# A change to a kernel

A Trainium2 kernel in Tile. Each change is traced through the code before it is run; then its result is given, and at the end why.

## The inputs

From the reference program:

~~~python
kernel_name = 'mk_adaln_d2_jaxref_r4_b434e5'
~~~

The reference program's inputs, by name, type and shape:

~~~text
L0_attn_hidden_states: float32 [4, 1024, 256]
L0_attn_Wq: float32 [256, 256]
L0_attn_Wk_down: float32 [64, 256]
L0_attn_Wv_down: float32 [64, 256]
L0_attn_q_to_latent: float32 [16, 16, 64]
L0_attn_v_up: float32 [16, 64, 16]
L0_attn_Wout: float32 [256, 256]
L0_ffn_Wr: float32 [256, 16]
L0_ffn_br: float32 [16]
L0_ffn_W1: float32 [16, 256, 256]
L0_ffn_b1: float32 [16, 256]
L0_ffn_g1: float32 [16, 256]
L0_ffn_be1: float32 [16, 256]
L0_ffn_W2: float32 [16, 256, 256]
L0_ffn_b2: float32 [16, 256]
L0_c: float32 [4, 256]
L0_wmod: float32 [256, 1536]
L1_attn_w_qkv: float32 [768, 256]
L1_attn_w_proj: float32 [256, 256]
L1_attn_b_proj: float32 [256]
L1_attn_w_dwc: float32 [256, 3]
L1_attn_b_dwc: float32 [256]
L1_ffn_router_w: float32 [256, 8]
L1_ffn_router_b: float32 [8]
L1_ffn_expert_w: float32 [8, 256, 256]
L1_ffn_expert_b: float32 [8, 256]
L1_c: float32 [4, 256]
L1_wmod: float32 [256, 1536]
~~~

## The kernel

This version passes the check below. Parts that the changes do not touch are left out, as marked.

~~~python
from contextlib import ExitStack
import concourse.bass as bass
import concourse.tile as tile
from concourse import mybir
from concourse.masks import make_identity
from concourse._compat import with_exitstack
F32 = mybir.dt.float32
I32 = mybir.dt.int32
AF = mybir.ActivationFunctionType
ALU = mybir.AluOpType
AX = mybir.AxisListType
PSUM = bass.MemoryType.PSUM
P = 128
B, N, C = 4, 1024, 256
NT = N // P
CC = C // P
H, D, L = 16, 16, 64
NG = 4
E0, E1 = 16, 8
# ... lines 20 to 26 stand in the diff
    def __init__(self):
        self.tasks, self.riders = [], []
        self.over = 0
    def step(self, pieces=1, rides=1):
        pieces -= self.over
        while pieces > 0 and self.tasks:
            done = next(self.tasks[0], None)
            if done is None:
                self.tasks.pop(0)
            else:
                pieces -= done
        self.over = max(-pieces, 0)
        for _ in range(rides):
            if self.riders and next(self.riders[0], self) is self:
                self.riders.pop(0)
    def finish_tasks(self):
        while self.tasks:
            self.step(rides=0)
    def drain(self):
        while self.tasks or self.riders:
            self.step()
def bcast(ap, axis, n):
    shape = list(ap.shape)
    shape.insert(axis, n)
    return ap.unsqueeze(axis).to_broadcast(shape)
def rsqrt(nc, pool, out, var, n, eps):
    half = pool.tile([P, n], F32, tag="rs_half", name="rs_half")
# ... lines 54 to 70 stand in the diff
    mv = work.tile([P, NT, 2], F32, tag="ln_mv", name="ln_mv")
    rstd = work.tile([P, NT], F32, tag="ln_rstd", name="ln_rstd")
    for t in range(NT):
        nc.vector.bn_stats(st[:, t, :], k.x[b][:, t, :])
        nc.vector.bn_aggr(mv[:, t, :], st[:, t, :])
# ... lines 76 to 80 left out
def layer_norm_T(k, b, hT, layer, psum, psum_tag):
    for _ in layer_norm_steps(k, b, hT, layer, psum, psum_tag):
        pass
def layer_norm_steps(k, b, hT, layer, psum, psum_tag):
    nc, pool = k.nc, k.work
    mv, rstd = k.statistics.pop((layer, b), None) or (yield from row_statistics(k, pool, b))
# ... lines 87 to 89 left out
    def normalised(q):
        if k.xn is not None:
# ... lines 92 to 94 left out
        for i in range(4):
            t = 4 * q + i
            if k.scalar_norm:
                nc.scalar.activation(
                    xn[:, i, :], k.x[b][:, t, :], AF.Identity,
                    bias=nmr[:, t : t + 1], scale=rstd[:, t : t + 1],
# ... lines 101 to 109 left out
    for q in range(2):
        for cc in range(CC):
            ps = psum.tile([P, 512], F32, tag=psum_tag, name="ps_lnT")
            for i in range(4):
                nc.tensor.transpose(
                    ps[:, i * P : (i + 1) * P], xn[:, i, cc * P : (cc + 1) * P], k.ident
                )
            scale = k.modT[layer][:, 2 + cc, b : b + 1]
            shift = k.modT[layer][:, cc, b : b + 1]
            dst = hT[:, cc, q * 512 : (q + 1) * 512]
            if cc == 0 and not k.scalar_norm:
                nc.vector.tensor_scalar(dst, ps, scale, shift, ALU.mult, ALU.add)
            else:
                nc.scalar.activation(dst, ps, AF.Identity, bias=shift, scale=scale)
# ... lines 124 to 126 left out
def setup_mod(k, layer, psum, tiles):
    nc = k.nc
    w, r, sign, mag = tiles
    pr = psum.tile([P, 512], F32, name="ps_rows")
    for cc in range(CC):
        for i in range(3):
            nc.tensor.matmul(
                pr[32 * i : 32 * i + 32, :], lhsT=k.sc[:, layer, cc], rhs=w[i][:, cc],
# ... lines 135 to 146 stand in the diff
            nc.vector.tensor_scalar(r[rows, scale], r[rows, scale], 1.0, None, ALU.add)
        if gate is not None:
            g = r[rows, gate]
            nc.vector.tensor_scalar(sign[rows], g, 0.0, 2.0, ALU.is_ge, ALU.mult)
            nc.vector.scalar_tensor_tensor(mag[rows], g, -1.0, g, ALU.mult, ALU.max)
            nc.vector.tensor_scalar(mag[rows], mag[rows], 0.25, None, ALU.max)
            nc.vector.scalar_tensor_tensor(g, sign[rows], -1.0, mag[rows], ALU.add, ALU.mult)
        nc.sync.dma_start(k.rows[layer][:, 16 * p : 16 * p + 512], r[rows])
SHIFT, SCALE, GATE = range(3)
def spread_rows(k, pool, layer, part, which, name, b0=0, nb=B):
    t = pool.tile([P, nb, C], F32, tag=name, name=name, bufs=1)
    lo = (3 * which + part) * C
    k.nc.sync.dma_start(t, bcast(k.rows[layer][b0 : b0 + nb, lo : lo + C], 0, P))
    return t
def add_gated(k, b, t, n, value, gate):
    nc = k.nc
    nc.gpsimd.tensor_tensor(value, value, bcast(gate, 1, n), ALU.mult)
    xs = k.x[b][:, t : t + n, :]
    nc.gpsimd.tensor_tensor(xs, xs, value, ALU.add)
# ... lines 166 to 180 left out
SUM_LO, SUM_HI = 2.0**-80, 2.0**40
def attention0(ctx, k, a, after_batch=lambda b: None):
    nc = k.nc
    k.scalar_norm = False
    wp = ctx.enter_context(k.tc.tile_pool(name="a0_w", bufs=1, reuse_waits="tile"))
# ... lines 186 to 196 left out
    hT = wp.tile([P, CC, N], F32, tag="hT", name="hT")
    vs[0] = wp.tile([P, NT, H, 32], F32, tag="v0", name="v0")
    k.work = work = ctx.enter_context(k.tc.tile_pool(name="a0_work", bufs=2, reuse_waits="tile"))
    ps_s = ctx.enter_context(k.tc.tile_pool(name="a0_ps_s", bufs=3, space=PSUM, reuse_waits="tile"))
    ps_o = ctx.enter_context(k.tc.tile_pool(name="a0_ps_o", bufs=1, space=PSUM, reuse_waits="tile"))
    ps_m = ctx.enter_context(k.tc.tile_pool(name="a0_ps_m", bufs=1, space=PSUM, reuse_waits="tile"))
    class Spread:
        early, turn = True, 0
        def tile(self, shape, dtype, tag=None, name=None):
            self.turn += 1
            if self.early and self.turn % 4:
                full = ps_s.tile([P, 2, 512], dtype, tag="s", name=name)[:, 0, :]
            else:
                full = ps_m.tile([P, 512], dtype, tag="m", name=name)
            size = 1
            for n in shape[1:]:
                size *= n
            full = full[: shape[0], :size]
            if len(shape) == 2:
                return full
            names = "abc"[: len(shape) - 1]
            return full.rearrange(
                f"p ({' '.join(names)}) -> p {' '.join(names)}", **dict(zip(names, shape[1:]))
            )
# ... lines 221 to 223 left out
    for dst, name in ((wkd, "wkd"), (q2l, "q2l"), (wvd, "wvd"), (vup, "vup"), (wq, "wq"), (wo, "wo")):
# ... lines 225 to 234 left out
    for cc in range(CC):
        ps = misc.tile([P, 2, C], F32, name="ps_wkv")
# ... lines 237 to 250 left out
    recs = k.recs
# ... lines 252 to 303 left out
        for ps in pair:
# ... lines 305 to 315 left out
    def finish(b, g, o, qc, po, onT):
        turned = work.tile([P, 16, 32], F32, tag="turned", name="turned")
        nc.vector.transpose(turned.rearrange("p n d -> p (n d)"), po)
        rec = recs[:, 8 * b + 4 * g + 2 * o + qc].rearrange("p i j -> p (i j)")
# ... lines 320 to 325 left out
    def project(b, onT):
        wg = work.tile([P, CC, C], F32, tag="wg", name="wg", bufs=1)
        nc.vector.tensor_tensor(wg, wo, bcast(gates.pop(b), 1, CC), ALU.mult)
        for t in range(0, NT, 2):
# ... lines 330 to 336 left out
            xs = k.x[b][:, t : t + 2, :]
# ... lines 338 to 342 left out
    around = k.around.tasks
    def sums():
        for b in range(B):
            on = ons[b % 2]
            for g in range(2):
                for o in range(2):
                    for qc, pieces in enumerate(SUMS):
# ... lines 350 to 360 left out
                        finish(b, g, o, qc, po, on)
            projects.append(project(b, on))
            around.append(projects[-1])
            after_batch(b)
    k.misc = misc
    around.append(prepare(0, 0))
    k.around.finish_tasks()
    setup_mod(k, 1, misc, mod)
    misc.early = False
    with k.tc.manual_schedule(engines={mybir.EngineType.Pool}):
        summing = sums()
        wanted = next(summing)
        for n, (b, g, o, u) in enumerate(units):
            if n == 8:
                k.clear_rows()
            if (o, u) == (0, 0):
                while (b, g) not in ready:
                    k.around.step(rides=0)
                coming = (b, 1) if g == 0 else (b + 1, 0)
                if coming[0] < B:
                    around.insert(0, prepare(*coming))
            while wanted is not None and wanted <= n - 2:
                wanted = next(summing, None)
            exps[b, g, o, u] = scores(b, g, o, u)
            k.around.step(2 if b in (1, 2) and n % 4 == 3 else 1)
        misc.early = True
        for _ in summing:
            pass
        while projects[-1] in around:
# ... lines 390 to 399 stand in the diff
    flag = pool.tile([1, 1], I32, tag="flag", name="flag")
    nc.gpsimd.memset(ones, 1.0)
    good = pool.tile([P, 1], F32, tag="good", name="good")
    nc.vector.tensor_reduce(good, k.good, AX.X, ALU.add)
    ps = psum.tile([1, 1], F32, tag="m", name="ps_good")
    nc.tensor.matmul(ps, lhsT=good, rhs=ones, start=True, stop=True)
    assert not k.fits
    whole = 3 * B * N * H + SORTS * P
    nc.vector.tensor_scalar(flag, ps, float(whole) - 0.5, None, ALU.is_lt)
# ... lines 409 to 412 left out
def attention0_general(ctx, k, a):
    nc = k.nc
    k.xn, k.scalar_norm = None, False
    wp = ctx.enter_context(k.tc.tile_pool(name="a0_w", bufs=1, reuse_waits="tile"))
    k.work = work = ctx.enter_context(k.tc.tile_pool(name="a0_work", bufs=2, reuse_waits="tile"))
    ps_s = ctx.enter_context(k.tc.tile_pool(name="a0_ps_s", bufs=2, space=PSUM, reuse_waits="tile"))
    ps_t = ctx.enter_context(k.tc.tile_pool(name="a0_ps_t", bufs=2, space=PSUM, reuse_waits="tile"))
    ps_o = ctx.enter_context(k.tc.tile_pool(name="a0_ps_o", bufs=2, space=PSUM, reuse_waits="tile"))
# ... lines 421 to 426 left out
    for dst, name in ((wkd, "wkd"), (q2l, "q2lp"), (wq, "wqp"), (wvd, "wvd"), (vup, "vup"), (wo, "wo")):
        nc.scalar.dma_start(dst, a[name])
    gate = spread_rows(k, wp, 0, GATE, 0, "gate_a0")
    wk = wp.tile([P, CC, NG * P], F32, tag="wk", name="wk")
    wv = wp.tile([P, CC, C], F32, tag="wv", name="wv")
    for cc in range(CC):
        ps = ps_o.tile([P, 512], F32, tag="o", name="ps_wk")
        nc.tensor.matmul(ps, lhsT=wkd[:, cc * P : (cc + 1) * P], rhs=q2l, start=True, stop=True)
        nc.vector.tensor_copy(wk[:, cc, :], ps)
        ps = ps_o.tile([P, 512], F32, tag="o", name="ps_wv")
# ... lines 437 to 461 left out
    def prepare(b, g):
        if g == 0:
            hT = batch["hT"] = work.tile([P, CC, N], F32, tag="hT", name="hT", bufs=1)
# ... lines 465 to 478 left out
        hT = batch["hT"]
# ... lines 480 to 482 left out
        for dst, w in ((qT, wq), (kT, wk)):
# ... lines 484 to 528 left out
    def attend(b, g, on):
# ... lines 530 to 555 left out
        for qc in range(2):
# ... lines 557 to 567 left out
            pt = ps_o.tile([P, 4, 4, 32], F32, tag="o", name="ps_oT")
# ... lines 569 to 572 left out
            rec = work.tile([P, 4, 4], F32, tag="rec", name="rec")
# ... lines 574 to 579 left out
    def project(b, on):
        for t in range(0, NT, 2):
            pt = ps_o.tile([P, 2, CC, P], F32, tag="o", name="ps_onT")
# ... lines 583 to 602 left out
    for n, (b, g) in enumerate(groups):
        if g == 0:
            on = work.tile([P, NT, C], F32, tag="on", name="on", bufs=1)
        coming = prepare(*groups[n + 1]) if n + 1 < len(groups) else iter(())
# ... lines 607 to 618 left out
    at = pool.tile([P, nt, ne], F32, tag=f"at_{name}", name=f"at_{name}")
# ... lines 620 to 633 left out
def route_logits(k, hT, wr, br, ne, work, logits):
    nc = k.nc
    ps = k.misc.tile([P, P], F32, tag="m", name="ps_route")
    for cc in range(CC):
# ... lines 638 to 642 left out
    turned = work.tile([P, P], F32, tag="turned", name="turned", bufs=1)
    nc.vector.tensor_copy(turned, ps)
    yield 1
    pt = k.misc.tile([P, 4, 32], F32, tag="m", name="ps_logits")
# ... lines 647 to 661 left out
PARTS = ((0, 1), (2,), (3,))
HB = 2
HT = HB * NT
# ... lines 665 to 674 left out
        self.tiles, self.most = held_tiles(k, nt * P * ns, ne), most_tiles(nt * P * ns, ne)
        self.before = pool.tile([P, P], F32, tag="before", name="before")
# ... lines 677 to 699 left out
        other.nt, other.tiles, other.most = nt, held_tiles(self.k, rows, self.ne), most_tiles(rows, self.ne)
# ... lines 701 to 710 left out
        ps = k.misc.tile([P, 2, nt, ne], F32, tag="m", name="ps_rank")
# ... lines 712 to 744 left out
        at = pool.tile([P, nt, ne], F32, tag="at_second", name="at")
# ... lines 746 to 796 left out
class Rows:
    def __init__(self, k, tiles, name):
        self.k, self.tiles = k, tiles
# ... lines 800 to 804 left out
    def part(self, tiles):
        return self.ap[tiles[0] * P : (tiles[-1] + 1) * P, :].rearrange("(t p) c -> p t c", p=P)
    def load(self, dst, tiles):
        i = self.k.nc.sync.dma_start(dst, self.part(tiles)).ins
# ... lines 809 to 814 left out
def routed_rows(k, work, b, statistics, scale, shift, wr, br, ne, logits, scalar):
    nc = k.nc
    mv, rstd = statistics
    if scalar:
        nc.vector.scalar_tensor_tensor(mv[:, :, 0], mv[:, :, 0], -1.0, rstd, ALU.mult, ALU.mult)
    def normalised(q):
        h = work.tile([P, 4, C], F32, tag="h", name="h")
        for i in range(4):
            t = 4 * q + i
            if scalar:
                k.pin(nc.scalar.activation(
                    h[:, i], k.x[b][:, t], AF.Identity, bias=mv[:, t, 0:1], scale=rstd[:, t : t + 1]
                ))
                continue
            k.pin(nc.vector.scalar_tensor_tensor(
                h[:, i], k.x[b][:, t], mv[:, t, 0:1], scale, ALU.subtract, ALU.mult
            ))
            nc.vector.scalar_tensor_tensor(
                h[:, i], h[:, i], rstd[:, t : t + 1], shift, ALU.mult, ALU.add
            )
            if i % 2:
# ... lines 836 to 841 stand in the diff
        nc.sync.dma_start(k.rows_in[b].part(range(4 * q, 4 * q + 4)), h)
        return h
    h = yield from normalised(0)
    for q in range(2):
        hT = work.tile([P, CC, 512], F32, tag="hT", name="hT", bufs=1)
        for cc in range(CC):
            ps = k.misc.tile([P, 512], F32, tag="m", name="ps_lnT")
            for i in range(4):
# ... lines 850 to 856 stand in the diff
                yield 1
        yield from route_logits(k, hT, wr, br, ne, work, logits[:, 4 * q : 4 * q + 4])
class Experts0:
    def __init__(self, k, a):
        self.k, self.a = k, a
# ... lines 862 to 865 left out
        keep = self.keep = self.kept.enter_context(
            k.tc.tile_pool(name="f0_keep", bufs=2, reuse_waits="tile")
        )
        rt = self.rt = self.routing.enter_context(
            k.tc.tile_pool(name="f0_route", bufs=1, reuse_waits="tile")
        )
        self.work = self.routing.enter_context(
            k.tc.tile_pool(name="f0_rows", bufs=2, reuse_waits="tile")
        )
        self.wr, self.br = load_router(k, rt, a["wr"], a["br"], E0)
        self.g1 = rt.tile([E0, C], F32, tag="g1", name="g1")
        self.be1 = rt.tile([E0, C], F32, tag="be1", name="be1")
        nc.sync.dma_start(self.g1, a["g1"])
        nc.sync.dma_start(self.be1, a["be1"])
        self.sorting = Sorting(k, rt, E0, 2, HT)
    def rows(self, b, scalar):
        k, rt = self.k, self.rt
        hf, i = divmod(b, HB)
        if i == 0:
            self.scale, self.shift = (
# ... lines 886 to 889 left out
        statistics = yield from row_statistics(k, self.work, b)
# ... lines 891 to 894 left out
    def sort(self, hf):
        k, rt, keep, sorting, logits = self.k, self.rt, self.keep, self.sorting, self.logits
# ... lines 897 to 910 left out
        pt = k.misc.tile([P, 2, CC, sorting.tiles], F32, tag="m", name="ps_gain")
# ... lines 912 to 920 left out
        part = keep.tile([P, 2, HT], F32, tag="part", name="part")
# ... lines 922 to 932 left out
    def send(self, hf, index):
# ... lines 934 to 939 left out
        coming = [fetch(0), fetch(2)]
# ... lines 941 to 948 left out
    def run(self, early):
# ... lines 950 to 952 left out
        with k.tc.using_default_side("right"):
            wp = stack.enter_context(k.tc.tile_pool(name="f0_w", bufs=1, reuse_waits="tile"))
# ... lines 955 to 971 left out
        def fetch(hf, tiles):
            xss = []
            for i in range(0, len(tiles), 2):
                xs = rows.pop(0)
# ... lines 976 to 980 left out
        def arrive(tiles, xss):
            xTs = []
            for i, xs in zip(range(0, len(tiles), 2), xss):
# ... lines 984 to 992 left out
                xT = work.tile([P, 2, CC, P], F32, tag="xT", name="xT", bufs=3)
# ... lines 994 to 1036 left out
        def turned(hf, tiles, at, h):
            gain = self.state[hf][2]
            n = len(tiles)
            acts = []
            for i in range(0, n, 2):
                m = min(2, n - i)
                pt = ps_t.tile([P, 2, CC, P], F32, tag="t", name="ps_hT")
                for j in range(m):
                    for cc in range(CC):
                        tr = nc.tensor.transpose(
                            pt[:, j, cc], h[:, i + j, cc * P : (cc + 1) * P], k.ident
                        )
                        if j == cc == 0:
                            k.pin(tr)
                act = work.tile([P, 2, CC, P], F32, tag="act", name="act")
                for j in range(m):
                    for cc in range(CC):
                        t = tiles[i + j]
                        o = nc.scalar.activation(
                            act[:, j, cc], pt[:, j, cc], AF.Gelu,
                            bias=gain[:, 1, cc, t : t + 1], scale=gain[:, 0, cc, t : t + 1],
                        )
                        if j == cc == 0:
                            k.pin(o)
                acts.append(act)
            return acts
        def output(hf, tiles, at, acts):
            n = len(tiles)
            for i in range(0, n, 2):
                m = min(2, n - i)
                po = ps_o.tile([P, 2, C], F32, tag="o", name="ps_y")
                for j in range(m):
                    for cc in range(CC):
                        mm = nc.tensor.matmul(
                            po[:, j], lhsT=acts[i // 2][:, j, cc], rhs=w2[:, cc, bass.ds(at[i + j], C)],
                            start=cc == 0, stop=cc == CC - 1,
                        )
                        if j == cc == 0:
                            k.pin(mm)
# ... lines 1076 to 1081 left out
                nc.sync.dma_start(k.results0[hf].part(tiles[i : i + m]), y[:, :m])
                k.around.step(rides=1 + i // 2)
        if not early:
            k.around.tasks += [self.rows(0, True), self.rows(1, True), self.sort(0)]
            k.around.drain()
            k.around.tasks += [self.rows(2, True), self.rows(3, True), self.sort(1)]
            k.around.drain()
        groups = [
            (hf, list(range(g, min(g + GT, sorting.tiles))))
            for hf in range(B // HB)
            for g in range(0, sorting.tiles, GT)
        ]
        most = len(groups) // (B // HB)
        def second_half():
            k.around.drain()
            self.routing.close()
            self.back = self.kept.enter_context(
# ... lines 1099 to 1111 stand in the diff
        waiting = []
# ... lines 1113 to 1122 stand in the diff
                second_half()
            if n + 2 < len(groups):
                coming.append(fetch(*groups[n + 2]))
            normalised(*now)
            waiting.append((hf, *now[:3]))
            if last:
                output(*last[:3], acts)
            if n == most + 1:
# ... lines 1131 to 1137 stand in the diff
        k.awaited = self.combine(1)
        k.around.tasks.append(k.awaited)
        stack.close()
    def next_statistics(self, b):
        self.k.statistics[1, b] = yield from row_statistics(self.k, self.back, b)
    def combine(self, hf):
        k, work = self.k, self.back
        nc = k.nc
        index, _, _, part = self.state[hf]
        coming = []
        def fetch(n):
            ys = work.tile([P, 2, C], F32, tag="ys", name="ys", bufs=7)
            coming.append(ys)
            for s in range(2):
                self.sorting.gather(ys[:, s], k.results0[hf], index[:, s, n : n + 1])
# ... lines 1153 to 1155 left out
        for n in range(HT):
# ... lines 1157 to 1159 left out
            ys = coming.pop(0)
            k.pin(nc.scalar.activation(
                out[:, j], ys[:, 0], AF.Identity, scale=part[:, 0, n : n + 1]
            ))
            k.pin(nc.vector.scalar_tensor_tensor(
                out[:, j], ys[:, 1], part[:, 1, n : n + 1], out[:, j], ALU.mult, ALU.add
            ))
            if j == 3:
                b, t = HB * hf + n // NT, n % NT - 3
                xs = k.x[b][:, t : t + 4]
# ... lines 1170 to 1177 left out
def attention1(ctx, k, a, after_batch=lambda b: None):
    nc = k.nc
    k.xn, k.scalar_norm = None, True
    wp = ctx.enter_context(k.tc.tile_pool(name="a1_w", bufs=1, reuse_waits="tile"))
    k.work = work = ctx.enter_context(k.tc.tile_pool(name="a1_work", bufs=2, reuse_waits="tile"))
    ps_p = ctx.enter_context(k.tc.tile_pool(name="a1_ps_p", bufs=3, space=PSUM, reuse_waits="tile"))
    ps_m = ctx.enter_context(k.tc.tile_pool(name="a1_ps_m", bufs=3, space=PSUM, reuse_waits="tile"))
    ps_k = ctx.enter_context(k.tc.tile_pool(name="a1_ps_k", bufs=1, space=PSUM, reuse_waits="tile"))
    HC = H // CC
# ... lines 1187 to 1196 left out
    gate = spread_rows(k, wp, 1, GATE, 0, "gate_a1")
    nc.vector.tensor_scalar(dw[:, :, 1], dw[:, :, 1], 1.0, None, ALU.add)
    same = wp.tile([P, P], F32, tag="same", name="same")
    nc.gpsimd.memset(same, 1.0)
    nc.gpsimd.affine_select(
        out=same, in_=same, compare_op=ALU.is_ge, fill=0.0,
        base=0, pattern=[[-D, P // D], [0, D]], channel_multiplier=1,
    )
    nc.gpsimd.affine_select(
        out=same, in_=same, compare_op=ALU.is_ge, fill=0.0,
        base=D - 1, pattern=[[D, P // D], [0, D]], channel_multiplier=-1,
# ... lines 1208 to 1214 stand in the diff
        nc.scalar.activation(r, ps, AF.Relu)
        nc.scalar.activation(out, r, AF.Square, bias=eps)
        nc.vector.scalar_tensor_tensor(out, r, 1e-6, out, ALU.add, ALU.mult)
    def front(b):
        hT = work.tile([P, CC, N], F32, tag="hT", name="hT")
        yield from layer_norm_steps(k, b, hT, 1, ps_m, "m")
# ... lines 1221 to 1228 left out
        for t in range(NT):
            ps = ps_p.tile([P, 512], F32, tag="p", name="ps_k")
            for cc in range(CC):
                k.anchor = nc.tensor.matmul(
                    ps, lhsT=hT[:, cc, t * P : (t + 1) * P], rhs=wqkv[:, cc, C:],
# ... lines 1234 to 1238 left out
            total = recs[:, 0, b, t]
            nc.vector.tensor_reduce(total, k3.rearrange("p (h d) -> p h d", d=D), AX.X, ALU.add)
            v = work.tile([P, H, D + 1], F32, tag="v", name="v", bufs=3)
# ... lines 1242 to 1247 left out
            if len(waiting) > 2:
                product(*waiting.pop(0))
            yield
        qT = qTs[b] = work.tile([P, CC, N], F32, tag="qT", name="qT")
        for cc in range(CC):
            for q in range(2):
# ... lines 1254 to 1261 left out
                if waiting:
                    product(*waiting.pop(0))
# ... lines 1264 to 1274 left out
    def back(b):
# ... lines 1276 to 1282 left out
        for cc in range(CC):
            nc.gpsimd.memset(o[:, cc, 0:1], 0.0)
            nc.gpsimd.memset(o[:, cc, N + 1 : N + 2], 0.0)
        for q in range(2):
            on = work.tile([P, 4, C], F32, tag="on", name="on")
# ... lines 1288 to 1303 left out
            for cc in range(CC):
                pt = ps_m.tile([P, 512], F32, tag="m", name="ps_oT")
# ... lines 1306 to 1310 left out
            xs = k.x[b][:, 4 * q : 4 * q + 4, :]
            nc.vector.tensor_tensor(xs, xs, bcast(bg, 1, 4), ALU.add)
            yield
        for cc in range(CC):
            nc.scalar.activation(
                y[:, cc], o[:, cc, 1 : N + 1], AF.Identity, bias=db[:, cc, :], scale=dw[:, cc, 1:2]
# ... lines 1317 to 1322 left out
        for t in range(0, NT, 2):
            pt = ps_m.tile([P, 2, C], F32, tag="m", name="ps_pr")
            for i in range(2):
                for cc in range(CC):
                    k.anchor = nc.tensor.matmul(
                        pt[:, i, :], lhsT=y[:, cc, (t + i) * P : (t + i + 1) * P],
                        rhs=wg[:, cc, :], start=cc == 0, stop=cc == CC - 1,
                    ).ins
            xs = k.x[b][:, t : t + 2, :]
            nc.vector.tensor_tensor(xs, xs, pt, ALU.add)
            yield
    k.misc = ps_m
    for b in range(B + 1):
        while b == HB and k.awaited in k.around.tasks:
            k.around.step()
        todo = ([front(b)] if b < B else []) + ([back(b - 1)] if b else [])
        pace = (6, 8, 6, 6, 12)[b]
        n = 0
        while todo:
            todo = [g for g in todo if next(g, k) is not k]
            n += pace
            k.around.step(n // 6)
# ... lines 1345 to 1354 stand in the diff
    wp = ctx.enter_context(k.tc.tile_pool(name="a1_w", bufs=1, reuse_waits="tile"))
    k.work = work = ctx.enter_context(k.tc.tile_pool(name="a1_work", bufs=2, reuse_waits="tile"))
    ps_m = ctx.enter_context(k.tc.tile_pool(name="a1_ps_m", bufs=5, space=PSUM, reuse_waits="tile"))
    ps_k = ctx.enter_context(k.tc.tile_pool(name="a1_ps_k", bufs=1, space=PSUM, reuse_waits="tile"))
    wqkv = wp.tile([P, CC, 3 * C], F32, tag="wqkv", name="wqkv")
# ... lines 1360 to 1368 left out
    gate = spread_rows(k, wp, 1, GATE, 0, "gate_a1")
# ... lines 1370 to 1372 left out
    same = wp.tile([P, P], F32, tag="same", name="same")
    nc.gpsimd.memset(same, 1.0)
    nc.gpsimd.affine_select(
        out=same, in_=same, compare_op=ALU.is_ge, fill=0.0,
        base=0, pattern=[[-D, P // D], [0, D]], channel_multiplier=1,
    )
    nc.gpsimd.affine_select(
        out=same, in_=same, compare_op=ALU.is_ge, fill=0.0,
# ... lines 1381 to 1384 left out
    for b in range(B):
        hT = work.tile([P, CC, N], F32, tag="hT", name="hT")
# ... lines 1387 to 1428 left out
        for cc in range(CC):
# ... lines 1430 to 1443 left out
        for q in range(2):
# ... lines 1445 to 1449 left out
            for cc in range(CC):
                pt = ps_m.tile([P, 512], F32, tag="m", name="ps_qT")
# ... lines 1452 to 1457 left out
        for cc in range(CC):
# ... lines 1459 to 1461 left out
            for q in range(2):
                pt = ps_m.tile([P, 512], F32, tag="m", name="ps_o")
                nc.tensor.matmul(
                    pt, lhsT=kv[:, cc, :], rhs=qT[:, cc, q * 512 : (q + 1) * 512],
# ... lines 1466 to 1469 left out
            nc.scalar.activation(
                y, o[:, 1 : N + 1], AF.Identity, bias=db[:, cc, :], scale=dw[:, cc, 1:2]
# ... lines 1472 to 1474 left out
        for t in range(0, NT, 2):
            pt = ps_m.tile([P, 2, C], F32, tag="m", name="ps_pr")
            for i in range(2):
                for cc in range(CC):
                    nc.tensor.matmul(
                        pt[:, i, :], lhsT=conv[:, cc, (t + i) * P : (t + i + 1) * P],
# ... lines 1481 to 1483 left out
            nc.vector.tensor_tensor(y, pt, bcast(bpr, 1, 2), ALU.add)
            add_gated(k, b, t, 2, y, gate[:, b])
class Experts1:
    def __init__(self, k, a, out):
# ... lines 1488 to 1491 left out
        with k.tc.using_default_side("right"):
            keep = self.keep = self.stack.enter_context(
                k.tc.tile_pool(name="f1_keep", bufs=1, reuse_waits="tile")
            )
            rt = self.rt = self.stack.enter_context(
                k.tc.tile_pool(name="f1_route", bufs=1, reuse_waits="tile")
            )
# ... lines 1499 to 1504 stand in the diff
        self.sortings = [whole if len(p) > 1 else fewer for p in PARTS]
        self.sent = set()
    def load_weights(self):
        k, a, nc = self.k, self.a, self.k.nc
        with k.tc.using_default_side("left"):
            wp = self.stack.enter_context(k.tc.tile_pool(name="f1_w", bufs=1, reuse_waits="tile"))
# ... lines 1511 to 1514 left out
        self.gate = spread_rows(k, wp, 1, GATE, 1, "gate_f1")
    def tasks_after(self, b):
        tasks = [self.rows(b)]
        for p, part in enumerate(PARTS):
            if b == part[-1]:
                tasks.append(self.sort(p))
        return tasks
    def rows(self, b):
        k, rt = self.k, self.rt
        part = next(p for p in PARTS if b in p)
# ... lines 1525 to 1537 stand in the diff
        k, rt, keep, sorting, logits = self.k, self.rt, self.keep, self.sortings[p], self.logits
        nc = k.nc
        nt = sorting.nt
        first, _, rtotal = softmax_parts(k, logits, rt)
        sel = rt.tile([P, 1, nt, E1], F32, tag="sel", name="sel")
        nc.vector.tensor_copy(sel[:, 0], first)
        part = keep.tile([P, nt], F32, tag=f"part{p}", name="part")
        nc.vector.tensor_copy(part, rtotal)
        yield 1
        index = keep.tile([P, 1, nt], I32, tag=f"index{p}", name="index")
        offset = keep.tile([1, sorting.tiles], I32, tag=f"offset{p}", name="offset")
        yield from sorting.sort(sel, rt, index, offset)
        k.around.riders.append(self.send(p, index))
        self.state[p] = index, offset, part
    def send(self, p, index):
        k = self.k
        pairs = [(b, t) for b in PARTS[p] for t in range(0, NT, 2)]
        def fetch(b, t):
            hs = self.work.tile([P, 2, C], F32, tag="hs", name="hs", bufs=4)
            k.nc.gpsimd.dma_start(hs, k.rows_in[b].part([t, t + 1]))
            return hs
        coming = [fetch(*pair) for pair in pairs[:2]]
        for i in range(len(pairs)):
            hs = coming.pop(0)
            if i + 2 < len(pairs):
                coming.append(fetch(*pairs[i + 2]))
# ... lines 1564 to 1567 left out
    def run(self, early):
        k = self.k
        nc = k.nc
        work = self.back = self.stack.enter_context(
            k.tc.tile_pool(name="f1_work", bufs=2, reuse_waits="tile")
        )
# ... lines 1574 to 1580 left out
        pairs = [
            (p, list(range(g, min(g + 2, s.tiles))))
            for p, s in enumerate(self.sortings)
            for g in range(0, s.tiles, 2)
        ]
        coming = []
        def fetch(n):
            for p, tiles in pairs[n + len(coming) : n + 5]:
                if p not in self.sent:
                    break
                xs = work.tile([P, 2, C], F32, tag="xs", name="xs", bufs=6)
                k.sorted1[p].load(xs[:, : len(tiles)], tiles)
                coming.append(xs)
        def tiles_of(p, tiles, xs):
            n = len(tiles)
            at = self.sortings[p].offsets(
                self.state[p][1], tiles, [mybir.EngineType.PE, mybir.EngineType.DVE]
            )
            ps = ps_x.tile([P, 2, CC, P], F32, tag="m", name="ps_xT")
            for j in range(n):
# ... lines 1601 to 1607 stand in the diff
                for cc in range(CC):
                    k.anchor = nc.tensor.matmul(
                        po[:, j], lhsT=xT[:, j, cc], rhs=self.we[:, cc, bass.ds(at[j], C)],
                        start=cc == 0, stop=cc == CC - 1,
                    ).ins
# ... lines 1613 to 1618 stand in the diff
            if p not in self.sent and before is not None:
                next(before, None)
                before = None
            while p not in self.sent:
                k.around.step(1, 2)
            fetch(n)
            now = tiles_of(p, tiles, coming.pop(0))
            next(now)
            if before is not None:
                next(before, None)
            before = now
# ... lines 1630 to 1635 stand in the diff
            k.around.step(2, 2)
        k.around.drain()
        self.stack.close()
        return again
    def combine(self, p):
        k, work = self.k, self.back
        nc = k.nc
        index, _, part = self.state[p]
        most = self.sortings[p].nt
        def fetch(n):
            ys = work.tile([P, C], F32, tag="ys", name="ys", bufs=6)
            self.sortings[p].gather(ys, k.results1[p], index[:, 0, n : n + 1])
            return ys
        coming = []
        for n in range(4):
            coming.append(fetch(n))
# ... lines 1652 to 1674 stand in the diff
    nc = tc.nc
    k = Ctx()
# ... lines 1677 to 1682 stand in the diff
    k.recs = keep.tile([P, 8 * B, 4, 4], F32, tag="recs", name="recs")
    k.ident = keep.tile([P, P], F32, tag="ident", name="ident")
    make_identity(nc, k.ident)
    k.falling = keep.tile([P, E0], F32, tag="falling", name="falling")
    nc.gpsimd.iota(
# ... lines 1688 to 1690 left out
    c = keep.tile([P, 2, CC, B], F32, tag="c", name="c")
    k.sc = keep.tile([P, 2, CC, 32], F32, tag="sc", name="sc")
    nc.gpsimd.memset(k.sc, 0.0)
    zero = keep.tile([P, C], F32, tag="zero", name="zero")
# ... lines 1695 to 1697 left out
    def load_c():
        for layer in range(2):
            nc.sync.dma_start(c[:, layer], a[f"c{layer}"])
        nc.scalar.activation(k.sc[:, :, :, :B], c, AF.Silu)
    def load_rest():
        for b in range(1, B):
            load_x(b)
    def clear_rows():
# ... lines 1706 to 1709 left out
        for buffer, p in zip(k.results1, PARTS):
# ... lines 1711 to 1721 left out
    def stages(first, second, early):
        for buffer in k.sorted0 + k.sorted1:
            buffer.writers.clear()
        k.around, k.statistics, k.xn, k.anchor = Around(), {}, None, None
# ... lines 1726 to 1740 left out
        with ExitStack() as s, tc.using_default_side("right"):
            if not early:
                with tc.tile_pool(name="f0_ps_end", bufs=2, space=PSUM, reuse_waits="tile") as k.misc:
                    k.around.drain()
# ... lines 1745 to 1813 left out
~~~

## The check

Each version is built for the chip and then run in the instruction-level simulator with its race detector on. The run must end, and the outputs must be finite and agree with the reference within bounds. A version can fail by a data race, a semaphore race, a deadlock, NaN or inf, wrong values, a read of memory that it has not written, or a refusal by the build. The simulator fills memory that was never written with NaN and refuses most reads of bytes that still belong to an earlier tile. Tile gives a tile its slot at its first write; tiles of one tag take their slots in the order in which the code first writes them, while other ready work may be reordered; a deadlock over slots is found when the kernel is built.

## Change 1, to the kernel above

~~~diff
--- before.py
+++ after.py
@@ -20,7 +20,8 @@
 LN_EPS = 1e-5
 NEG = -1.0e30
 LOWEST = -3.0e38
-RSQRT_SEED = float(0x5F3759DF - (1 << 31))
+RSQRT_SEED = float(0x5F3759DF - (1 << 22) - (1 << 31))
+CUBIC = 1.5**0.5
 class Ctx:
     pass
 class Around:
@@ -54,17 +55,17 @@
     seed = pool.tile([P, n], I32, tag="rs_seed", name="rs_seed")
     a = pool.tile([P, n], F32, tag="rs_a", name="rs_a")
     y = pool.tile([P, n], F32, tag="rs_y", name="rs_y")
-    nc.vector.tensor_scalar(half, var, eps, None, ALU.add)
+    nc.vector.tensor_scalar(half, var, eps, 0.5, ALU.add, ALU.mult)
     nc.vector.tensor_scalar(seed, half.bitcast(I32), 1, None, ALU.logical_shift_right)
     nc.vector.tensor_scalar(seed, seed, -1.0, RSQRT_SEED, ALU.mult, ALU.add)
-    nc.vector.tensor_scalar(half, half, 0.5, None, ALU.mult)
     src = seed.bitcast(F32)
-    for step in range(3):
-        nc.vector.tensor_tensor(a, src, src, ALU.mult)
-        nc.vector.tensor_tensor(a, a, half, ALU.mult)
-        dst = out if step == 2 else y
-        nc.vector.scalar_tensor_tensor(dst, a, -1.5, src, ALU.add, ALU.mult)
-        src = y
+    nc.vector.tensor_tensor(a, src, src, ALU.mult)
+    nc.vector.scalar_tensor_tensor(a, a, CUBIC, half, ALU.mult, ALU.mult)
+    nc.vector.scalar_tensor_tensor(a, a, -5.0 / 3.0 * CUBIC, a, ALU.add, ALU.mult)
+    nc.vector.scalar_tensor_tensor(y, a, 1.25 * CUBIC * CUBIC, src, ALU.add, ALU.mult)
+    nc.vector.tensor_tensor(a, y, y, ALU.mult)
+    nc.vector.tensor_tensor(a, a, half, ALU.mult)
+    nc.vector.scalar_tensor_tensor(out, a, -1.5, y, ALU.add, ALU.mult)
 def row_statistics(k, work, b):
     nc = k.nc
     st = work.tile([P, NT, 6], F32, tag="ln_st", name="ln_st")
@@ -135,12 +136,18 @@
                 start=cc == 0, stop=cc == CC - 1,
             )
     nc.vector.tensor_copy(r[:96], pr[:96])
-    pt = psum.tile([P, 4, 32], F32, name="ps_modT")
-    for j in range(4):
-        nc.tensor.transpose(pt[:, j], r[:32, j * P : (j + 1) * P], k.ident[:32, :32])
-    m = k.modT[layer]
-    nc.vector.tensor_copy(m[:, :2], pt[:, :2, :B])
-    nc.vector.tensor_scalar(m[:, 2:], pt[:, 2:, :B], 1.0, None, ALU.add)
+    for m, (shift, scale) in ((k.modT[layer], ((0, 0), (0, C))), (k.modF, ((32, C), (64, 0)))):
+        if m is k.modF and layer == 0:
+            continue
+        pt = psum.tile([P, 4, 32], F32, name="ps_modT")
+        for i, (p, c) in enumerate((shift, scale)):
+            for cc in range(CC):
+                nc.tensor.transpose(
+                    pt[:, CC * i + cc], r[p : p + 32, c + cc * P : c + (cc + 1) * P],
+                    k.ident[p : p + 32, p : p + 32],
+                )
+        nc.vector.tensor_copy(m[:, :2], pt[:, :2, :B])
+        nc.vector.tensor_scalar(m[:, 2:], pt[:, 2:, :B], 1.0, None, ALU.add)
     for p, scale, gate in ((0, slice(C, 2 * C), None), (32, None, slice(0, C)), (64, slice(0, C), slice(C, 2 * C))):
         rows = slice(p, p + B)
         if scale is not None:
@@ -390,10 +397,17 @@
             k.around.step(rides=2)
 def count_within(k, good, recs, low, high, count):
     nc = k.nc
-    nc.vector.tensor_scalar(good, recs, low, None, ALU.is_ge)
+    k.pin(nc.vector.tensor_scalar(good, recs, low, None, ALU.is_ge))
     nc.vector.tensor_scalar(recs, recs, high, None, ALU.is_le)
     nc.vector.tensor_tensor(good, good, recs, ALU.mult)
     nc.vector.tensor_reduce(count, good, AX.X, ALU.add)
+def count_sums(k, pool):
+    recs = [k.recs.rearrange("p n i j -> p (n i j)")]
+    recs += [k.recs1[:, i].rearrange("p b t h -> p (b t h)") for i in range(2)]
+    inverse = 1.0 / SUM_HI, 1.0 / SUM_LO
+    for i, (rec, (low, high)) in enumerate(zip(recs, (inverse, (SUM_LO, SUM_HI), inverse))):
+        good = pool.tile([P, 8 * B * H], F32, tag="xs", name="good", bufs=6)
+        count_within(k, good, rec, low, high, k.good[:, i : i + 1])
 def out_of_bounds(k, pool, psum):
     nc = k.nc
     ones = pool.tile([P, 1], F32, tag="ones", name="ones")
@@ -836,6 +850,7 @@
                 yield 1
         if scalar:
             yield 0.5
+        if scalar and scale is not None:
             nc.vector.tensor_tensor(h, h, bcast(scale, 1, 4), ALU.mult)
             nc.vector.tensor_tensor(h, h, bcast(shift, 1, 4), ALU.add)
             yield 1
@@ -850,7 +865,13 @@
                 nc.tensor.transpose(
                     ps[:, i * P : (i + 1) * P], h[:, i, cc * P : (cc + 1) * P], k.ident
                 )
-            nc.scalar.copy(hT[:, cc], ps)
+            if scale is None:
+                nc.scalar.activation(
+                    hT[:, cc], ps, AF.Identity,
+                    bias=k.modF[:, cc, b : b + 1], scale=k.modF[:, 2 + cc, b : b + 1],
+                )
+            else:
+                nc.scalar.copy(hT[:, cc], ps)
             if q == 0 and cc == CC - 1:
                 h = yield from normalised(1)
             else:
@@ -1099,13 +1120,8 @@
                 k.tc.tile_pool(name="f0_back", bufs=2, reuse_waits="tile")
             )
             self.gate = spread_rows(k, self.back, 0, GATE, 1, "gate_f0")
-            if early:
-                good = self.back.tile([P, 4, C], F32, tag="out", name="good")
-                count_within(
-                    k, good.rearrange("p t c -> p (t c)")[:, : 8 * B * 16],
-                    k.recs.rearrange("p n i j -> p (n i j)"),
-                    1.0 / SUM_HI, 1.0 / SUM_LO, k.good[:, 0:1],
-                )
+        if early:
+            k.around.step(3)
         load_weights(w1, b1, "1")
         coming = [fetch(*groups[n]) for n in range(2)]
         load_weights(w2, b2, "2")
@@ -1113,10 +1129,13 @@
         xTs = arrive(groups[0][1], coming.pop(0))
         for n, (hf, tiles) in enumerate(groups):
             last = waiting.pop(0) if len(waiting) > 1 else None
-            if last:
+            if last and n > 2:
                 acts = turned(*last)
             now = hidden(hf, tiles, xTs)
-            k.around.step()
+            if last and n == 2:
+                acts = turned(*last)
+            if n != 1:
+                k.around.step()
             if n + 1 < len(groups):
                 xTs = arrive(groups[n + 1][1], coming.pop(0))
             if n + 2 == most:
@@ -1131,7 +1150,8 @@
                 k.around.tasks.append(self.combine(0))
                 if early:
                     k.around.tasks += [self.next_statistics(b) for b in range(HB)]
-            k.around.step(2 if last else 4)
+            if last:
+                k.around.step(2)
         for last in waiting:
             output(*last[:3], turned(*last))
         k.around.finish_tasks()
@@ -1208,7 +1228,7 @@
     )
     same = same.rearrange("p (h d) -> p h d", d=D)
     kvs, qTs = {}, {}
-    recs = wp.tile([P, 2, B, NT, H], F32, tag="recs", name="recs")
+    recs = k.recs1
     eps = wp.tile([P, 1], F32, tag="eps", name="eps")
     nc.gpsimd.memset(eps, 1e-6)
     def cube(out, ps, r):
@@ -1345,10 +1365,6 @@
             n %= 6
         if b:
             after_batch(b - 1)
-    recs = recs.rearrange("p i b t h -> p i (b t h)")
-    for i, low, high in ((0, SUM_LO, SUM_HI), (1, 1.0 / SUM_HI, 1.0 / SUM_LO)):
-        good = work.tile([P, B * NT * H], F32, tag="on", name="good")
-        count_within(k, good, recs[:, i], low, high, k.good[:, 1 + i : 2 + i])
 def attention1_general(ctx, k, a):
     nc = k.nc
     k.xn, k.scalar_norm = None, False
@@ -1499,6 +1515,7 @@
             self.work = self.stack.enter_context(
                 k.tc.tile_pool(name="f1_rows", bufs=2, reuse_waits="tile")
             )
+        k.recs1 = keep.tile([P, 2, B, NT, H], F32, tag="recs", name="recs")
         self.wr, self.br = load_router(k, rt, a["rw"], a["rb"], E1)
         whole = Sorting(k, rt, E1, 1, NT * len(PARTS[0]))
         fewer = whole.of_fewer(rt, NT)
@@ -1525,13 +1542,15 @@
         i = b - part[0]
         if i == 0:
             self.logits = rt.tile([P, NT * len(part), E1], F32, tag="logits", name="logits")
-        scale, shift = (
-            spread_rows(k, rt, 1, which, 1, name, b, 1)
-            for which, name in ((SCALE, "scale_f1"), (SHIFT, "shift_f1"))
-        )
+        scale = shift = None
+        if len(part) > 1:
+            scale, shift = (
+                spread_rows(k, rt, 1, which, 1, name, b, 1)[:, 0]
+                for which, name in ((SCALE, "scale_f1"), (SHIFT, "shift_f1"))
+            )
         statistics = yield from row_statistics(k, self.work, b)
         yield from routed_rows(
-            k, self.work, b, statistics, scale[:, 0], shift[:, 0],
+            k, self.work, b, statistics, scale, shift,
             self.wr, self.br, E1, self.logits[:, i * NT : (i + 1) * NT], True,
         )
     def sort(self, p):
@@ -1601,7 +1620,15 @@
                 for cc in range(CC):
                     nc.tensor.transpose(ps[:, j, cc], xs[:, j, cc * P : (cc + 1) * P], k.ident)
             xT = work.tile([P, 2, CC, P], F32, tag="xT", name="xT", bufs=3)
-            nc.scalar.copy(xT[:, :n], ps[:, :n])
+            b = PARTS[p][0] if len(PARTS[p]) == 1 else None
+            if b is None:
+                nc.scalar.copy(xT[:, :n], ps[:, :n])
+            else:
+                for cc in range(CC):
+                    nc.scalar.activation(
+                        xT[:, :n, cc], ps[:, :n, cc], AF.Identity,
+                        bias=k.modF[:, cc, b : b + 1], scale=k.modF[:, 2 + cc, b : b + 1],
+                    )
             yield
             po = ps_o.tile([P, 2, C], F32, tag="o", name="ps_y")
             for j in range(n):
@@ -1613,6 +1640,8 @@
             y = work.tile([P, 2, C], F32, tag="y", name="y", bufs=3)
             for j in range(n):
                 nc.vector.tensor_tensor(y[:, j], po[:, j], self.be[:, bass.ds(at[j], C)], ALU.add)
+            if b is not None:
+                nc.vector.tensor_tensor(y[:, :n], y[:, :n], bcast(self.gate[:, b], 1, n), ALU.mult)
             nc.sync.dma_start(k.results1[p].part(tiles), y[:, :n])
         again, before = None, None
         for n, (p, tiles) in enumerate(pairs):
@@ -1630,6 +1659,8 @@
             if n + 1 == len(pairs) or pairs[n + 1][0] != p:
                 next(before, None)
                 before = None
+                if early and p + 2 == len(PARTS):
+                    count_sums(k, work)
                 if early and p + 1 == len(PARTS):
                     again = out_of_bounds(k, work, ps_x)
                 k.around.tasks.append(self.combine(p))
@@ -1652,23 +1683,28 @@
             yield 0.5
         for n in range(most):
             j = n % 2
-            if j == 0:
-                y = work.tile([P, 2, C], F32, tag="out", name="out")
-            k.pin(nc.scalar.activation(
-                y[:, j], coming.pop(0), AF.Identity, scale=part[:, n : n + 1]
-            ))
+            b, t = PARTS[p][n // NT], n % NT
+            ys = coming.pop(0)
+            if len(PARTS[p]) == 1:
+                xs = k.x[b][:, t]
+                k.pin(nc.vector.scalar_tensor_tensor(
+                    xs, ys, part[:, n : n + 1], xs, ALU.mult, ALU.add
+                ))
+            else:
+                if j == 0:
+                    y = work.tile([P, 2, C], F32, tag="out", name="out")
+                k.pin(nc.scalar.activation(y[:, j], ys, AF.Identity, scale=part[:, n : n + 1]))
             if n + 4 < most:
                 coming.append(fetch(n + 4))
-            if j == 1:
-                b, t = PARTS[p][n // NT], n % NT - 1
-                xs = k.x[b][:, t : t + 2]
+            if j == 1 and len(PARTS[p]) > 1:
+                xs = k.x[b][:, t - 1 : t + 1]
                 nc.vector.tensor_tensor(y, y, bcast(self.gate[:, b], 1, 2), ALU.mult)
                 nc.vector.tensor_tensor(xs, xs, y, ALU.add)
-                if t % 4 == 2:
-                    nc.sync.dma_start(
-                        self.out[b, (t - 2) * P : (t + 2) * P, :].rearrange("(t p) c -> p t c", p=P),
-                        k.x[b][:, t - 2 : t + 2, :],
-                    )
+            if t % 4 == 3:
+                nc.sync.dma_start(
+                    self.out[b, (t - 3) * P : (t + 1) * P, :].rearrange("(t p) c -> p t c", p=P),
+                    k.x[b][:, t - 3 : t + 1, :],
+                )
             yield 1
 @with_exitstack
 def two_layers(ctx: ExitStack, tc: tile.TileContext, a: dict, out: bass.AP):
@@ -1677,6 +1713,7 @@
     k.tc, k.nc, k.pin = tc, nc, tc.keep_in_program_order
     keep = ctx.enter_context(tc.tile_pool(name="keep", bufs=1, reuse_waits="tile"))
     k.modT = [keep.tile([P, 4, B], F32, tag=f"modT{i}", name=f"modT{i}") for i in range(2)]
+    k.modF = keep.tile([P, 4, B], F32, tag="modF", name="modF")
     k.rows = [tc.dram_tile((B, 6 * C), F32, name=f"rows{i}") for i in range(2)]
     k.x = [keep.tile([P, NT, C], F32, tag=f"x{b}", name=f"x{b}") for b in range(B)]
     k.good = keep.tile([P, 3 + SORTS], F32, tag="good", name="good")
~~~

### Trace

1. Hunks in order.
- Constants: `RSQRT_SEED` lowered by `1 << 22`; `CUBIC` added.
- `rsqrt`: `half` formed in one op; three Newton steps become one cubic step and one Newton step.
- `setup_mod`: a second set of four transposes from `r[32:64]` and `r[64:96]` into a new `ps_modT` tile; writes `k.modF` for layer 1.
- `count_within` pinned; new `count_sums` with tag `xs`, bufs 6.
- `routed_rows`: `scale is None` path; `hT` modulated through `k.modF`.
- `Experts0.run`: count removed; `step` calls moved; `turned` moved for n = 2.
- `attention1`: `recs = k.recs1`; its count removed.
- `Experts1`: `k.recs1` in `f1_keep`; `rows` skips `spread_rows` for single-batch parts; `tiles_of` modulates `xT` and gates `y`; `count_sums` call; `combine` split; `k.modF` in `keep`.

2. `rsqrt` seed. With v = var + eps, `half` is v/2, so its bits are bits(v) − 2^23 and the shift gives bits(v)/2 − 2^22. Then (M − 2^22 − 2^31) − (bits(v)/2 − 2^22) = M − 2^31 − bits(v)/2, the old seed: sign bit set, src = −y0. The constants agree.

3. Cubic step. Let u = v·y0². `a = src*src*CUBIC*half` = c·u/2, c² = 1.5. Next `(a − 5c/3)·a` = 1.5·(u²/4 − 5u/6) = 0.375u² − 1.25u. Adding 1.25·1.5 = 1.875 gives 15/8 − 10u/8 + 3u²/8, the third-order factor, which is 1 at u = 1. So `y` = factor·src stays negative. The last op gives `(y²·half − 1.5)·y` = (−1)·(−|y|), positive. Error: seed 3.4 %, u off by 7 %, cubic remainder (5/16)·0.07³ ≈ 1e-4, Newton 1.5·1e-8. Sign and accuracy both hold.

4. Layout of `modF`. The six parts of 256 columns lie in three row blocks of 512: rows 0: shift0, scale0; rows 32: gate0, shift1; rows 64: scale1, gate1. The later loop confirms it: `(32, None, slice(0, C))`, `(64, slice(0, C), slice(C, 2 * C))`. So `(32, C)` is shift1 and `(64, 0)` is scale1. The transposes read `r` before the in-place `+ 1.0` in program order, and `m[:, 2:]` gets its own `+ 1.0`. `r[:96]` is written by the copy from `pr[:96]`. Values are right.

5. PSUM writes of the `modF` transposes. Trips: i = 0, cc = 0, 1 read `r[32:64, 256:384]` and `r[32:64, 384:512]` with `k.ident[32:64, 32:64]` into `pt[:, 0]`, `pt[:, 1]`. Trips i = 1 read `r[64:96, 0:128]`, `r[64:96, 128:256]` with `k.ident[64:96, 64:96]` into `pt[:, 2]`, `pt[:, 3]`. `pt` is `[128, 4, 32]` fp32, 512 bytes a partition, one bank, all four quadrants. The Trainium skill, "TensorE: Matmul & The Clock Gate", takes the row tile from the operands' start partition and says matmuls in distinct row groups run concurrently, a few ns apart. So `pt[:, 1]` comes from row tile 32 and `pt[:, 2]` from row tile 64. The Trainium skill, "PSUM — Partial Sum Buffer", states that different row tiles must not access one bank at once, that software must synchronise them, and that such writes raised the collision error at 4 or more columns; these write 32.

6. What could order the second and third transpose? They write disjoint columns and only read `r` and `k.ident`, so no data dependency joins them. Tile gives two TensorE instructions on one tile queue order only. No other instruction is written between them, and all four become ready together once the copy into `r` and the slot of `pt` are there. The old code used `r[:32]` alone, row tile 0, and the `pr` matmuls differ in column tile, which is allowed. The `modT` trip has its own `pt` tile and stays on row tile 0. The conflict is new, and `setup_mod(k, 1, misc, mod)` reaches it inside `attention0`.

7. Readers of `modF`. `routed_rows` and `tiles_of` read it for b = 2, 3 in layer 1, after the write in `setup_mod`. Bias and scale are SBUF `[P, 1]` slices; the input is PSUM on ScalarE, legal. `Experts1.rows` passes `True` for `scalar`, so the `mv, scale` vector branch never sees `None`. `rows_in[b]` then holds unmodulated rows, and `tiles_of` applies `modF[:, cc]` per channel chunk on `ps[:, :n, cc]`; parts (2,) and (3,) hold one batch each, so one b serves every tile. `y` is gated along its free axis C before the store, and `combine` adds `ys·part`, the same product.

8. `combine` store. Pair path: old condition t = n % NT − 1 with t % 4 == 2, that is n % NT = 3 or 7, rows t − 2 to t + 2. New: t = 3 stores tiles 0–3, t = 7 stores 4–7, after the j = 1 add. Single path adds each tile before the test. Coverage is unchanged.

9. `count_sums`. `good` is `[128, 512]` fp32, 2 KiB, the size of `xs` `[128, 2, 256]`. `k.recs` has 32·16 = 512 columns and each `recs1[:, i]` 4·8·16 = 512. Bounds map to columns 0, 1, 2 as before, and 3·128·512 = 3·B·N·H. It runs at p = 1, before `out_of_bounds` at p = 2. Slots: `fetch(n)` keeps at most five tiles in `coming`, one is popped, leaving four; the finished tiles' readers are already written. Each `good` is consumed by VectorE ops written directly after it, so two free slots of six serve three in turn without a cycle. `recs1` now lives in `f1_keep`, open until `self.stack.close()`. Whether `back(b)` still reads `recs` is left out, but it precedes `run`.

10. `Experts0.run` loop. `waiting` has one entry after n = 0, two after n = 1, so `last` first exists at n = 2, where `acts` is set after `hidden`; for n > 2 before it. `output` always finds `acts`. The extra `step(3)` and the dropped steps shift when `sort` finishes; `second_half` drains first. The state that `fetch` needs is in lines left out.

11. Space. `recs1` is 4 KiB a partition, moved from `a1_w` to the longer-lived `f1_keep`; `modF` is 64 bytes. The total cannot be formed from the printed lines, so a refusal stays possible but unshown.

12. Weighing. The arithmetic, the modulation, the counts and the slots close. The open fault is steps 5 and 6: transposes from row tiles 32 and 64 into one `ps_modT` bank with only queue order between them, met early in layer 0. A space refusal would come earlier but has no printed support. The forecast is a PSUM bank conflict reported as a data race.

Verdict before the run: it fails with a data race (chance of passing: 24 in 100).

### Result

The version failed with a data race.

~~~text
PsumBankConflict: PSUM bank conflict (core 0): PE WRITE(ps_modT_351) and the earlier PE WRITE(ps_modT_351) both use PSUM bank 4, partitions 0-31, and nothing orders them: the earlier instruction is PE instruction #68 and engine PE is only synchronized with PE instructions through #60. PSUM collision: two Tensor Engine matmuls from different row tiles (stationary operands at SBUF partitions 32 and 64, tiling mode 32x128) write the same PSUM bank quadrant (partitions 0-127 and 0-127) without ordering. The PE array runs different row tiles of one tiling mode concurrently; on trn2 this is NRT error 1004 (PSUM_COLLISION) at 4 or more fp32 columns per matmul and silently wrong sums at 1-2 columns.
Prior Instruction I-353 :  PE Matmult out=[dt.float32@ps_modT_351_set+32:[[1024, 128], [1, 32]]] in=[dt.float32@ident_71_set+4128:[[128, 32], [1, 32]], dt.float32@mod_rows_219_set+33152:[[1024, 32], [1, 128]]] start_tensor_calc=True stop_tensor_calc=True is_transpose=True tile_size=(32, 128) tile_position=(32, 0) 
Current Instruction I-354 :  PE Matmult out=[dt.float32@ps_modT_351_set+64:[[1024, 128], [1, 32]]] in=[dt.float32@ident_71_set+8256:[[128, 32], [1, 32]], dt.float32@mod_rows_219_set+65536:[[1024, 32], [1, 128]]] start_tensor_calc=True stop_tensor_calc=True is_transpose=True tile_size=(32, 128) tile_position=(64, 0) 
~~~

## Trying a fix

Steps 5 and 6 found this fault: I-353 and I-354 are the second and third `modF` transposes, from row tiles 32 and 64 into `ps_modT_351`, bank 4. PE instruction #68 is unsynchronised beyond #60. Each row tile needs its own PSUM tile, evacuated separately.

~~~diff
--- before.py
+++ after.py
@@ -140,13 +140,15 @@
         if m is k.modF and layer == 0:
             continue
-        pt = psum.tile([P, 4, 32], F32, name="ps_modT")
         for i, (p, c) in enumerate((shift, scale)):
+            pt = psum.tile([P, CC, 32], F32, name="ps_modT")
             for cc in range(CC):
                 nc.tensor.transpose(
-                    pt[:, CC * i + cc], r[p : p + 32, c + cc * P : c + (cc + 1) * P],
+                    pt[:, cc], r[p : p + 32, c + cc * P : c + (cc + 1) * P],
                     k.ident[p : p + 32, p : p + 32],
                 )
-        nc.vector.tensor_copy(m[:, :2], pt[:, :2, :B])
-        nc.vector.tensor_scalar(m[:, 2:], pt[:, 2:, :B], 1.0, None, ALU.add)
+            if i == 0:
+                nc.vector.tensor_copy(m[:, :CC], pt[:, :, :B])
+            else:
+                nc.vector.tensor_scalar(m[:, CC:], pt[:, :, :B], 1.0, None, ALU.add)
     for p, scale, gate in ((0, slice(C, 2 * C), None), (32, None, slice(0, C)), (64, slice(0, C), slice(C, 2 * C))):
         rows = slice(p, p + B)
~~~

Live tiles hold different banks, and a reused bank waits for the VectorE read that itself waited for the earlier transposes, so row tiles 32 and 64 no longer meet unordered. The same name keeps the pool's tag. `Spread.turn` advances by two more in `setup_mod(k, 1, misc, mod)`, which shifts later choices of bank. A later fault, hidden by the early stop, in the counts or the `modF` path is the larger risk. Chance of passing: 77 in 100.

The patched version passed the check.

The run confirms that one `pt` per `i` trip cures the fault; the patched version was not run on a chip. The `k.modT` trips read row tile 0 only, so their split was not needed: allocating anew only for `k.modF` would do. Given up is the four transposes' shared tile: where the second `pt` reuses the first's slot, its transposes wait for `tensor_copy`. The feared later fault did not show. The try's sentence on the tag does not hold for `setup_mod(k, 1, misc, mod)`: `Spread.tile` passes `tag="s"` or `tag="m"` by `turn`, whatever the name. The cure does not rest on it.

## Why change 1 failed

The rule: different row tiles of one tiling mode must not write one bank quadrant without synchronisation. The message states it, and so does the Trainium skill, "PSUM — Partial Sum Buffer". Before the change all four transposes into `pt` read `r[:32]`, so only one row tile wrote the bank.

The fault would matter on a chip too (not run there): skill and message both give error 1004 at 4 or more fp32 columns, and these write 32.

The trace in hindsight. Steps 5 and 6 decided it and hold. Step 9 (readers of `recs` in `back(b)`), step 10 (state for `fetch`) and step 11 (space) rested on left-out lines, and step 4 inferred the row-block layout from the later loop. The failing version was built, which settles step 11's space doubt for it. The patched version differs in the `setup_mod` hunk alone and passes, so the change's other hunks fail nothing in the check; the pass alone does not prove each figure in the steps about them. The trace named no second fault.

To carry over. When a change adds matmuls or transposes whose operands start at different partitions (32 and 64 here), check whether they write the same quadrant of one PSUM bank: Tile gives two TensorE instructions on one tile queue order only, so row tiles of one tiling mode that meet there need separate banks, as a PSUM tile each gives, or a wait or an explicit drain between them.
